# A change to a kernel

A Trainium2 kernel in raw Bass. Each change is traced through the code before it is run; then its result is given, and at the end why.

## The inputs

From the reference program:

~~~python
kernel_name = 'mk_vit_tower_d2_tok_img768_r4_24424e'
~~~

The reference program's inputs, by name, type and shape:

~~~text
x: float32 [64, 3, 64, 64]
L0_tok_ln_gamma: float32 [3840]
L0_tok_ln_beta: float32 [3840]
L0_tok_w: float32 [3840, 192]
L0_tok_b: float32 [192]
L0_attn_w_qkv: float32 [192, 576]
L0_attn_b_qkv: float32 [576]
L0_attn_scale: float32 [12]
L0_attn_w_proj: float32 [192, 192]
L0_attn_b_proj: float32 [192]
L0_ffn_gumbel_weights: float32 [3]
L0_ffn_n1l_g: float32 [192]
L0_ffn_n1l_b: float32 [192]
L0_ffn_n1s_g: float32 [192]
L0_ffn_n1s_b: float32 [192]
L0_ffn_w_qkv: float32 [192, 576]
L0_ffn_w_proj: float32 [192, 192]
L0_ffn_b_proj: float32 [192]
L0_ffn_n2l_g: float32 [192]
L0_ffn_n2l_b: float32 [192]
L0_ffn_n2s_g: float32 [192]
L0_ffn_n2s_b: float32 [192]
L0_ffn_w_fc1: float32 [192, 768]
L0_ffn_b_fc1: float32 [768]
L0_ffn_w_fc2: float32 [768, 192]
L0_ffn_b_fc2: float32 [192]
L1_attn_W_attn: float32 [576, 192]
L1_attn_W_out: float32 [192, 192]
L1_attn_lambda_q1: float32 [8]
L1_attn_lambda_k1: float32 [8]
L1_attn_lambda_q2: float32 [8]
L1_attn_lambda_k2: float32 [8]
L1_ffn_Wg: float32 [192, 4]
L1_ffn_bg: float32 [4]
L1_ffn_We: float32 [4, 192, 8]
L1_ffn_be: float32 [4, 8]
L1_ffn_W1: float32 [4, 8, 192, 768]
L1_ffn_b1: float32 [4, 8, 768]
L1_ffn_W2: float32 [4, 8, 768, 192]
L1_ffn_b2: float32 [4, 8, 192]
~~~

## The kernel

This version passes the check below. Parts that the changes do not touch are left out, as marked.

~~~python
from contextlib import ExitStack
import numpy as np
import concourse.bass as bass
from concourse import mybir
from concourse.alu_op_type import AluOpType as ALU
ACT = mybir.ActivationFunctionType
F32 = mybir.dt.float32
U32 = mybir.dt.uint32
I32 = mybir.dt.int32
F16 = mybir.dt.float16
AX_X = mybir.AxisListType.X
P = 128
B, NCH, IMG, PATCH = 64, 3, 64, 16
SIDE = IMG // PATCH
NTOK = SIDE * SIDE
TOK = B * NTOK
T = TOK // P
TB = P // NTOK
D = 192
# ... lines 20 to 25 left out
IB = B // 2
HID = 768
MC = HID // P
NSH = 5
NF = NCH * ((PATCH + 2) ** 2 - 4)
FC, FP = 8, P
# ... lines 32 to 37 left out
NE = G * E
EPS_LN, EPS_GATE = 1e-5, 1e-6
LAMBDA_INIT = 0.8 - 0.6 * float(np.exp(-0.3 * 12))
KSEL = KG * KE
SLOTS = TOK
W2N = MC * D + MC
AHEAD = 4
STAGE = 2
REST = D - P
W1N = HID + MC // 2 * P
ROWN = D + NE
MAXT = KSEL * T + NE
GROUPS = ((0, 4), (4, 8))
WEIGH = 4
FIRST = 16
CELL = E * E + E
PACK, PACKED = 3, (NE + 1) // 3
NEG = -1.0e30
def tower_order():
    return [
        ("tok", "T", 0), ("pixels", "T", (0, 6)), ("ln", "A", 0), ("put", "A", 0), ("xT", "A", 0), ("pixels", "T", (6, 8)), ("qk", "A", (0, 0)),
        ("tok", "T", 1), ("ln", "A", 1), ("qk", "A", (0, 1)), ("front", "A", (0, 0)), ("put", "A", 1), ("front", "A", (0, 1)), ("xT", "A", 1),
        ("back", "A", (0, 0)), ("qk", "A", (1, 0)), ("back", "A", (0, 1)), ("bias", "A", 0), ("V", "A", 0), ("av", "A", (0, 0)), ("V", "A", 1), ("gumbel", "B", 0), ("av", "A", (0, 1)),
        ("av", "A", (0, 2)), ("av", "A", (0, 3)), ("av", "A", (0, 4)), ("qk", "A", (1, 1)), ("av", "A", (0, 5)), ("ln", "z", 0),
        ("front", "A", (1, 0)), ("put", "z", 0), ("back", "A", (1, 0)), ("front", "A", (1, 1)), ("ln", "B", 0), ("back", "A", (1, 1)),
        ("put", "B", 0), ("av", "A", (1, 0)), ("xT", "B", 0), ("V", "B", 0), ("av", "A", (1, 1)), ("av", "A", (1, 2)), ("qk", "B", (0, 0)),
        ("qk", "B", (0, 1)), ("front", "B", (0, 0)), ("back", "B", (0, 0)), ("av", "A", (1, 3)), ("front", "B", (0, 1)), ("back", "B", (0, 1)),
        ("av", "A", (1, 4)), ("av", "B", (0, 0)), ("av", "A", (1, 5)), ("ln", "z", 1), ("av", "B", (0, 1)), ("put", "z", 1), ("ln", "B", 1),
        ("av", "B", (0, 2)), ("put", "B", 1), ("xT", "B", 1), ("av", "B", (0, 3)), ("av", "B", (0, 4)), ("qk", "B", (1, 0)), ("qk", "B", (1, 1)),
        ("front", "B", (1, 0)), ("av", "B", (0, 5)), ("ln", "M", 0), ("V", "B", 1), ("put", "M", 0), ("xT", "M", 0), ("back", "B", (1, 0)),
        ("lambda", "D", 0), ("front", "B", (1, 1)), ("back", "B", (1, 1)), ("fc1", "M", (0, 0, 3)), ("av", "B", (1, 0)), ("fc1", "M", (0, 1, 3)),
        ("av", "B", (1, 1)), ("fc2", "M", 0), ("fc2", "M", 1), ("ffn", "M", 0), ("ffn", "M", 1), ("fc2", "M", 2), ("ffn", "M", 2), ("fc2", "M", 3),
        ("av", "B", (1, 2)), ("ffn", "M", 3), ("av", "B", (1, 3)), ("ln", "D", 0), ("av", "B", (1, 4)), ("put", "D", 0), ("av", "B", (1, 5)),
        ("ln", "M", 1), ("put", "M", 1), ("xT", "D", 0), ("heads_in", "D", 0), ("xT", "M", 1), ("heads_in", "D", 1), ("fc1", "M", (1, 0, 2)),
        ("scores", "D", 0), ("probs", "D", 0), ("fc1", "M", (1, 0, 1)), ("heads_in", "D", 2), ("fc1", "M", (1, 0, 0)), ("scores", "D", 1),
        ("fc1", "M", (1, 1, 2)), ("heads_out", "D", 0), ("heads_proj", "D", 0), ("scores", "D", 2), ("heads_in", "D", 3), ("heads_add", "D", 0), ("fc1", "M", (1, 1, 1)),
        ("probs", "D", 1), ("probs", "D", 2), ("fc1", "M", (1, 1, 0)), ("scores", "D", 3),
        ("fc2", "M", 4), ("ffn", "M", 4), ("ln", "D", 1), ("heads_out", "D", 1), ("probs", "D", 3), ("put", "D", 1), ("xT", "D", 1), ("heads_proj", "D", 1),
        ("heads_in", "D", 4), ("heads_add", "D", 1), ("fc2", "M", 5), ("scores", "D", 4), ("ffn", "M", 5), ("ln", "D", 2), ("heads_out", "D", 2),
        ("probs", "D", 4), ("put", "D", 2), ("xT", "D", 2), ("heads_proj", "D", 2), ("heads_in", "D", 5), ("heads_add", "D", 2), ("fc2", "M", 6),
        ("scores", "D", 5), ("ffn", "M", 6), ("ln", "D", 3), ("heads_out", "D", 3), ("probs", "D", 5), ("put", "D", 3), ("xT", "D", 3),
        ("heads_proj", "D", 3), ("heads_in", "D", 6), ("heads_add", "D", 3), ("ln", "R", 0), ("fc2", "M", 7), ("scores", "D", 6), ("ffn", "M", 7),
        ("ln", "D", 4), ("heads_out", "D", 4), ("probs", "D", 6), ("put", "D", 4), ("xT", "D", 4), ("heads_proj", "D", 4),
# ... lines 81 to 88 stand in the diff
    order = [(c, i, j) for c in range(NCH) for i in range(-1, PATCH + 1) for j in range(-1, PATCH + 1)
             if not (i in (-1, PATCH) and j in (-1, PATCH))]
    moves = [(0, 0), (0, -1), (0, 1), (-1, 0), (1, 0)]
    rows = np.full((NSH, FC * FP), -1, np.int64)
    for f, (c, i, j) in enumerate(order):
        for v, (di, dj) in enumerate(moves):
            pi, pj = i - di, j - dj
            if 0 <= pi < PATCH and 0 <= pj < PATCH:
                rows[v, f] = (pi * PATCH + pj) * NSH * NCH + v * NCH + c
    return order, rows
def attended(n, s):
    return tuple(4 * n + s - d if 0 <= s - d < 4 else None for d in range(3))
def group(L, n):
    return (n + 3, n + 4) if L == "D" and n else GROUPS[n]
def repeat(ap, axis, n):
    ap = ap.unsqueeze(axis)
    shape = list(ap.shape)
    shape[axis] = n
    return ap.broadcast_to(shape)
def vit_tower(nc, a, out):
    ctx = ExitStack()
    with ctx:
        def sb(name, shape, dtype=F32):
            return ctx.enter_context(nc.sbuf_tensor(name, shape, dtype))
        normed_rows = nc.dram_tensor("normed_rows", (TOK + P, ROWN), F32, kind="Internal").ap()
        sems = {}
        def sem(name):
            if name not in sems:
                sems[name] = ctx.enter_context(nc.semaphore(name))
            return sems[name]
        ident = sb("ident", [P, P])
        ones = sb("ones", [P, P])
        blockmask = sb("blockmask", [P, TB])
        headmask = sb("headmask", [HC, QH])
        selfmask = sb("selfmask", [HC, NTOK])
        tri = sb("tri", [P, E * E])
        fold = sb("fold", [FP, 2 * NSH * FC + FC])
        gamma5 = fold[:, 0:NSH * FC].rearrange("p (v c) -> p v c", v=NSH)
        beta5 = fold[:, NSH * FC:2 * NSH * FC].rearrange("p (v c) -> p v c", v=NSH)
        cnt = fold[:, 2 * NSH * FC:]
        cnt_wide = sb("cnt_wide", [FP, FC, SQ])
        square_rows = sb("square_rows", [P, TOK // 4])
        minus_half = sb("minus_half", [P, T])
        tokb = sb("tokb", [1, D])
        bias = {name: sb(f"bias_{name}", [P, D]) for name in ("A", "B", "M", "BS", "MS")}
# ... lines 134 to 142 left out
        weights["D"] = sb("wqkvD", [HC, 2, 3 * D])
        wout = {L: sb(f"wout{L}", [HC, 2, D]) for L in "ABS"}
        wout["D"] = sb("woutD", [P, 2, D])
# ... lines 146 to 177 left out
        v_space = sb("v_space", [P, T * D + FC])
# ... lines 179 to 199 left out
        w5 = view(FP, NSH * FC * D).rearrange("p (c v n) -> p c v n", c=FC, v=NSH)
        xf, xsq = [], []
        for n in range(2):
            xf.append(view(FP, FC * HALF).rearrange("p (c t) -> p c t", c=FC))
            xsq.append(view(FP, FC * HALF).rearrange("p (c t) -> p c t", c=FC))
        weff = v_space[0:FP, :].rearrange("p (c n) -> p c n", c=FC)
# ... lines 206 to 208 left out
        beta_wide = zx[0:FP, T * D:T * D + ONPE * FC * SQ].rearrange("p (v c m) -> p v c m", v=ONPE, c=FC)
# ... lines 210 to 245 left out
        cT = view(NE, T * P).rearrange("p (t x) -> p t x", t=T)
# ... lines 247 to 295 left out
        def plan(step, L, n):
# ... lines 297 to 318 left out
                if q is not None:
                    use(5 + turn[L, q] % 2, L, "oT", q)
                if p is not None:
                    use(7, L, "proj", p)
            elif step == "bias":
                use(7, "bias")
            elif step == "fc1":
                half, part, i = n
                for m in range(3 * part, 3 * part + 3):
                    use(m % 3, "fc1", i, m)
            elif step == "fc2":
                use(n % 3 if n < 4 else n % 2, "fc2", n)
            elif step == "heads_in":
                use(4 + n % 2, L, "qk", n)
                use(6, L, "V", n)
            elif step == "heads_out":
                use(7, L, "oT", n)
            elif step == "heads_proj":
                use(3, L, "proj", n)
            elif step == "norm":
                for q in range(*GROUPS[n]):
                    use(q % 2, "R", "xT", q)
                use(2, "logit", n)
            elif step == "places":
                use(4, "place", n)
            elif step == "counts":
                use(4, "counts")
            elif step == "table":
                use(0, "table", 0)
                use(5, "table", 1)
            elif step == "cT":
                use(0, "cT", GROUPS[n][0])
            elif step == "begin":
                for q in range(*GROUPS[n], 2):
                    use(1 + q // 2 % 2, "y0", q)
        for entry in ORDER:
            plan(*entry)
        use(3, "landed")
        moe_base = list(used)
        lots = {}
        def load(eng, lot, dst, src):
            lots[lot] = lots.get(lot, 0) + 16
            eng.dma_start(dst, src).then_inc(sem(f"in_{lot}"), 16)
        LOT = {"fold": 16, "const": 16 * 4, "late": 16 * 6, "A": 16 * 2, "B": 16 * 2, "D": 16 * 2, "mlp": 16 * 2, "small": 16 * 10, "tokb": 16,
               "route": 16 * 2}
        def loaded(eng, lot):
            eng.wait_ge(sem(f"in_{lot}"), LOT[lot])
        halves = "(k p) n -> p k n"
        def load_expert(eng, u, e):
            one = bass.ds(e, 1)
            eng.dma_start(mo_w1[u], a["moe_w1"][one].rearrange("o p n -> p (o n)")).then_inc(sem(f"in_expert{u}"), 16)
            eng.dma_start(mo_w2[u], a["moe_w2"][one].rearrange("o p n -> p (o n)")).then_inc(sem(f"in_expert{u}"), 16)
        def expert_start(eng, e, least):
            return eng.value_load(starts[0:1, bass.ds(e, 1)], min_val=least, max_val=MAXT)
        block = ctx.enter_context(nc.Block())
        @block.sync
        def _(sp):
            load(sp, "fold", fold[:], a["fold"])
            for c in range(FC):
                sp.dma_start(w5[:, c], a["w5"][c]).then_inc(sem(f"in_filters{c}"), 16)
                sp.dma_start(xf[0][:, c], a["xf"][c, :, 0:HALF]).then_inc(sem(f"in_pixels{c}"), 16)
            load(sp, "tokb", tokb[:], a["tokb"])
            for c in range(FC):
                sp.dma_start(xf[1][:, c], a["xf"][c, :, HALF:TOK]).then_inc(sem(f"in_later{c}"), 16)
            load(sp, "const", ident[:], a["ident"])
            load(sp, "const", headmask[:], a["headmask"])
            load(sp, "const", selfmask[:], a["selfmask"])
            load(sp, "small", cols_sb[:], a["cols"])
            load(sp, "A", weights["A"][:], a["wqkvA"].rearrange(halves, p=HC))
            load(sp, "A", wout["A"][:], a["woutA"].rearrange(halves, p=HC))
            load(sp, "const", blockmask[:], a["blockmask"])
            load(sp, "small", gum[:, 0:3], a["gum"].broadcast_to([P, 3]))
            load(sp, "small", lamv[:], a["lamv"].broadcast_to([P, 4, 8]))
            load(sp, "small", b1_sb[:], a["b1"])
            for L in "ABM":
                load(sp, "small", bias[L][:], a[f"bias{L}"].broadcast_to([P, D]))
            load(sp, "small", b2all[:], a["moe_b2"])
            load(sp, "small", route[:], a["route"].broadcast_to([P, G + NE]))
            load(sp, "small", wr[:], a["wr"].rearrange(halves, p=HC))
            for L in "BD":
                load(sp, L, weights[L][:], a[f"wqkv{L}"].rearrange(halves, p=HC))
                load(sp, L, wout[L][:], a[f"wout{L}"].rearrange(halves, p=HC) if L == "B" else a["woutD"])
            for name, dst in (("tri", tri), ("slot1", slot1), ("prefix", prefix), ("steps", steps), ("numbers", numbers), ("iota", iota)):
                load(sp, "late", dst[:], a[name])
            load(sp, "mlp", w1, a["w1"].rearrange(halves, p=HC))
            load(sp, "mlp", w2[:], a["w2"].rearrange("(m p) n -> p m n", p=P))
            was_read(sp, "fc2", T - 1)
            for u in range(2):
                load_expert(sp, u, u)
            was_read(sp, "D", "proj", T - 1)
            for u in range(2, AHEAD):
                load_expert(sp, u, u)
            sp.wait_ge(sem("pad_ready"), 1)
            sp.dma_start(out[TOK:TOK + P, :], padrow[:, 0:D]).then_inc(sem("padding_begun"), 16)
            sp.dma_start(normed_rows[TOK:TOK + P, :], padrow).then_inc(sem("rows_stored"), 16)
            for g, (t0, t1) in enumerate(GROUPS):
                sp.wait_ge(sem("chosen"), g + 1)
                sp.dma_start(normed_rows[t0 * P:t1 * P, :].rearrange("(t p) n -> p t n", p=P), xrow[:, t0:t1, :]).then_inc(sem("rows_stored"), 16)
                for t in range(t0, t1):
                    was_read(sp, "y0", t - t % 2)
                    sp.dma_start(out[t * P:(t + 1) * P, :], y[:, t, :]).then_inc(sem("sums_begun"), 16)
            sp.wait_ge(sem("padding_begun"), 16)
            sp.wait_ge(sem("sums_begun"), 16 * T)
        COL = {"bqkA": 0, "n1l": 4, "n1s": 8, "n2l": 12, "n2s": 16, "scaleA": 20, "bvA": 22}
        @block.gpsimd
        def _(pool):
            step = [0]
            def link(ins):
# ... lines 427 to 433 left out
            def widen_count():
                loaded(pool, "fold")
# ... lines 436 to 441 left out
            def gumbel():
                loaded(pool, "small")
                loaded(pool, "B")
                loaded(pool, "mlp")
# ... lines 446 to 449 left out
                for p0, p1, k, c0, c1, g in ((0, KEEP[2], 0, 0, KEEP[2], 4), (KEEP[2], HC, 0, 0, KEEP[2], 3),
                                             (0, HC, 0, KEEP[2], KEEP[1], 3), (0, HC, 0, KEEP[1], D, 0),
                                             (0, HC, 1, 0, D, 0)):
                    times(wout["S"][p0:p1, k, c0:c1], wout["B"][p0:p1, k, c0:c1], g, p0, p1)
                for L in "BM":
                    for c0, c1, g in ((0, KEEP[2], 4), (KEEP[2], KEEP[1], 3), (KEEP[1], D, 0)):
                        times(bias[L + "S"][:, c0:c1], bias[L][:, c0:c1], g, 0, P)
# ... lines 457 to 469 left out
            def add_bias(L, n):
                if n == 0:
                    loaded(pool, "small")
                if L == "A":
                    pool.wait_ge(sem("bias_made"), 1)
                by = bias[L + "S"] if L in "BM" and n else bias[L]
                res = h if L == "A" else z
# ... lines 477 to 495 left out
            for step_name, L, n in ORDER:
                if step_name == "tok":
                    tok_rstd(n)
                elif step_name == "xT" and L == "A":
                    clear_values(n)
                    if n == 1:
                        loaded(pool, "late")
                        nc.gpsimd.tensor_copy(iota_wide[:], repeat(iota[:], 2, KSEL)).then_inc(sem("iota_widened"), 1)
                elif step_name == "ln":
                    ln_rstd(L, n)
                    if L == "R" and n == 0:
# ... lines 507 to 509 left out
                elif step_name == "V" and L == "A":
# ... lines 511 to 515 left out
            loaded(pool, "late")
# ... lines 517 to 568 left out
        def _(act):
            def square(n, c0, c1):
                for c in range(c0, c1):
# ... lines 572 to 576 left out
            loaded(act, "fold")
            nc.scalar.activation(beta_wide.rearrange("p v c m -> p (v c) m"), repeat(fold[:, NSH * FC:(NSH + ONPE) * FC], 2, SQ), ACT.Copy).then_inc(sem("beta_widened"), 1)
            square(0, 0, FC)
            square(1, 0, FC // 2)
# ... lines 581 to 583 left out
            square(1, FC // 2, FC)
            AFFINE = {"A": None, "B": (COL["n1l"], COL["n1s"]), "M": (COL["n2l"], COL["n2s"]), "D": None}
# ... lines 586 to 601 left out
            def transposed_rows(t0, t1):
                for t in range(t0, t1):
                    ps = filled(act, "R", "xT", t)
                    nc.scalar.activation(xT[:, :, t * P:(t + 1) * P], ps[0:HC, 0:2 * P].rearrange("p (k x) -> p k x", k=2), ACT.Copy).then_inc(free_of("R", "xT", t), 1)
# ... lines 606 to 610 left out
            def number_rows(t0, t1):
                for t in range(t0, t1):
                    act.wait_ge(sem("row_hot"), t + 1)
                    hot = row_hot[:, t, :, :].rearrange("p x k -> p (x k)")
                    nc.scalar.activation(hot, hot, ACT.Copy, scale=less_tok[:, t:t + 1]).then_inc(sem("row_numbers"), 1)
            def chosen_columns(t0, t1):
                ps = filled(act, "cT", t0)
                nc.scalar.activation(cT[:, t0:t1, :].rearrange("p t x -> p (t x)"), ps[0:NE, 0:(t1 - t0) * P], ACT.Copy).then_inc(free_of("cT", t0), 1)
# ... lines 619 to 622 left out
            def store_qk(L, n, f):
                for o in (f, 2 + f):
                    ps = filled(act, L, "qk", n, o)
                    if L == "A":
# ... lines 627 to 630 left out
            def store_v(L, n):
                for t in range(4 * n, 4 * n + 4):
                    ps = filled(act, L, "V", t)
                    v = ps[:, 0:D].rearrange("p (h q x) -> p h q x", q=2, x=HD)
                    if L == "A" and t == 4 * n:
# ... lines 636 to 638 left out
            def exps(L, n, f):
                if L == "A":
# ... lines 641 to 644 left out
                nc.scalar.activation(p, p, ACT.Exp, scale={"A": 1.0, "B": HD ** -0.5}[L]).then_inc(sem(f"{L}_exp"), 1)
# ... lines 646 to 674 left out
            loaded(act, "small")
            act.wait_ge(sem("ones_set"), 2)
            for step_name, L, n in ORDER:
# ... lines 678 to 702 left out
                elif step_name == "norm":
                    transposed_rows(*GROUPS[n])
                elif step_name == "gates":
                    gate_exps(n)
                elif step_name == "rows":
                    number_rows(*n)
                elif step_name == "cT":
                    chosen_columns(*GROUPS[n])
                elif step_name == "begin":
# ... lines 712 to 727 left out
                after = expert_start(act, e + 2, 1) if e + 2 <= NE else None
                expert(e, first, end)
                first, end = end, after
        @block.vector
        def _(dve):
            step = [0]
            def link(ins):
                step[0] += 1
                ins.then_inc(sem("dve_step"), 1)
                dve.wait_ge(sem("dve_step"), step[0])
            tt, ts, stt = nc.vector.tensor_tensor, nc.vector.tensor_scalar, nc.vector.scalar_tensor_tensor
            loaded(dve, "fold")
            nc.vector.tensor_copy(weff[:, :, D:D + 1], cnt.unsqueeze(2)).then_inc(sem("means_column"), 1)
            def beta_part(c):
                if c:
                    dve.wait_ge(sem("beta_step"), c)
                    ins = stt(out=betasum, in0=w5[:, c, ONPE, :], scalar=beta5[:, ONPE, c:c + 1], in1=betasum, op0=ALU.mult, op1=ALU.add)
                else:
                    ins = ts(out=betasum, in0=w5[:, c, ONPE, :], scalar1=beta5[:, ONPE, c:c + 1], scalar2=None, op0=ALU.mult)
                ins.then_inc(sem("beta_step"), 1)
            def fold_part(c):
                dve.wait_ge(sem("weff"), c + 1)
                if c:
                    dve.wait_ge(sem("fold_step"), c)
                    ins = tt(out=foldsum, in0=foldsum, in1=weff[:, c, 0:D], op=ALU.add)
                else:
                    ins = nc.vector.tensor_copy(foldsum, weff[:, c, 0:D])
                ins.then_inc(sem("fold_step"), 1)
            for c in range(FC):
                dve.wait_ge(sem(f"in_filters{c}"), 16)
                ins = ts(out=weff[:, c, 0:D], in0=w5[:, c, 0, :], scalar1=gamma5[:, 0, c:c + 1], scalar2=None, op0=ALU.mult)
                for v in range(NSH):
                    if v:
                        ins = stt(out=weff[:, c, 0:D], in0=w5[:, c, v, :], scalar=gamma5[:, v, c:c + 1], in1=weff[:, c, 0:D], op0=ALU.mult, op1=ALU.add)
                    step[0] += v < NSH - 1
                    ins.then_inc(sem("weff" if v == NSH - 1 else "dve_step"), 1)
                    if c and v == 0:
                        fold_part(c - 1)
                    if c and v == 2:
                        beta_part(c - 1)
                    if v < NSH - 1:
# ... lines 769 to 775 stand in the diff
                    filled(dve, "tok", 1)
                    nc.vector.tensor_copy(cbias[:], bank[0][:, 256:256 + D])
                    link(nc.vector.tensor_copy(colsum[:], bank[1][:, 256:256 + D]))
                s = slice(4 * n, 4 * n + 4)
                for t in range(4 * n, 4 * n + 4):
                    ps = filled(dve, "tok", t)
                    ins = nc.vector.tensor_copy(tokst[:, t, 0:2], ps[:, D:D + 2])
                link(ins)
                link(tt(out=tokst[:, s, 2:3], in0=tokst[:, s, 0:1], in1=tokst[:, s, 0:1], op=ALU.mult))
                link(tt(out=tokst[:, s, 2:3], in0=tokst[:, s, 1:2], in1=tokst[:, s, 2:3], op=ALU.subtract))
                ts(out=tokst[:, s, 2:3], in0=tokst[:, s, 2:3], scalar1=EPS_LN, scalar2=None, op0=ALU.add).then_inc(sem("tokvar"), 1)
                dve.wait_ge(sem("tokrstd"), n + 1)
                link(ts(out=tokst[:, s, 3:4], in0=tokst[:, s, 3:4], scalar1=-1.0, scalar2=None, op0=ALU.mult))
                for t in range(4 * n, 4 * n + 5):
                    if t < 4 * n + 4:
                        ps = bank[uses["tok", t][0]]
                        stt(out=tmpt[:, t % 2, :], in0=colsum[:], scalar=tokst[:, t, 0:1], in1=ps[:, 0:D], op0=ALU.mult, op1=ALU.subtract).then_inc(free_of("tok", t), 1)
                    if t > 4 * n:
                        q = t - 1
                        was_read(dve, "tok", q)
                        link(stt(out=h[:, q, :], in0=tmpt[:, q % 2, :], scalar=tokst[:, q, 3:4], in1=cbias[:], op0=ALU.mult, op1=ALU.add))
            ln = {}
            def ln_stats(L, n):
                src = h if L == "R" else STREAMS[L][0]
                t0, t1 = group(L, n)
                if L == "z":
                    was_read(dve, "A", "proj", 4 * n + 3)
                elif L == "B":
                    dve.wait_ge(sem("normed_z"), 4 * n + 4)
                elif L == "M":
                    was_read(dve, "B", "proj", 4 * n + 3)
                elif L == "R":
                    for t in range(t0, t1):
                        was_read(dve, "D", "proj", t)
                for t in range(t0, t1):
                    ins = nc.vector.bn_stats(out=stats[:, t, :], in_=src[:, t, :])
                link(ins)
                for t in range(t0, t1):
                    ins = nc.vector.bn_aggr(out=mv[:, t, :], in_=stats[:, t, :])
                ins.then_inc(sem("ln_stats"), 1)
                ln[L, n] = len(ln) + 1
            STREAMS = {"A": (h, xn), "z": (h, z), "B": (z, xn), "M": (z, xn), "D": (h, xn)}
# ... lines 818 to 829 left out
            def softmax_front(L, n, f):
# ... lines 831 to 833 left out
                if L == "A":
# ... lines 835 to 838 left out
                tt(out=p, in0=sc, in1=repeat(smx[:, f, :], 2, NTOK), op=ALU.subtract).then_inc(sem("A_shifted") if L == "A" else free_of(L, "score", n, f), 1)
# ... lines 840 to 845 left out
            def attend(L, n, s):
                res = {"A": h, "B": z}[L]
# ... lines 848 to 881 left out
            def choose_top(which, lg, R, n, k):
# ... lines 883 to 885 left out
                if which == "E":
                    cells = cmpa[:, 0:R * CELL]
# ... lines 888 to 898 left out
                else:
                    a4 = cmpa[:, 4 * G * CELL:4 * G * CELL + R * n * n].rearrange("p (r a b) -> p r a b", a=n, b=n)
# ... lines 901 to 903 left out
                    link(tt(out=a4, in0=a4, in1=repeat(least, 1, R), op=ALU.is_ge))
                link(nc.vector.reduce_sum(chosen, a4, AX_X))
                link(ts(out=chosen, in0=chosen, scalar1=float(k), scalar2=None, op0=ALU.is_lt))
            def top_gates(which, R, n, order):
# ... lines 908 to 914 left out
            def normalize_rows(n):
                dve.wait_ge(sem("ln_rstd"), ln["R", n])
# ... lines 917 to 919 left out
            def gates(g, t0, t1):
                R = t1 - t0
                if g == 0:
                    loaded(dve, "late")
# ... lines 924 to 926 left out
                lg = ps[:, 0:R * (G + NE)].rearrange("p (r e) -> p r e", r=R)
                tt(out=lgG[:, 0:R, :], in0=lg[:, :, 0:G], in1=repeat(route[:, 0:G], 1, R), op=ALU.add)
                tt(out=lgE.rearrange("p (r g) e -> p r (g e)", r=R), in0=lg[:, :, G:G + NE], in1=repeat(route[:, G:G + NE], 1, R), op=ALU.add).then_inc(free_of("logit", g), 1)
                was_read(dve, "logit", g)
                choose_top("E", lgE, R * G, E, KE)
                choose_top("G", lgG, R, G, KG)
                top_gates("E", R * G, E, 2 * g + 1)
                top_gates("G", R, G, 2 * g + 2)
                for name, dst in (("sel", sel[:, t0:t1, :]), ("d", xrow[:, t0:t1, D:ROWN])):
                    ins = tt(out=dst.rearrange("p r (g e) -> p r g e", g=G), in0=gview("E", name).rearrange("p (r g) e -> p r g e", r=R),
# ... lines 937 to 943 left out
            def slots(g, t0, t1):
                R = t1 - t0
                ps = filled(dve, "place", g)
                place = ps[:, 0:R * NE].rearrange("p (t e) -> p t e", t=R)
                mine = key[:, t0:t1, :]
                tt(out=mine, in0=place, in1=repeat(slot1[:], 1, R), op=ALU.add).then_inc(free_of("place", g), 1)
# ... lines 950 to 985 left out
            def number_tokens(part, c0, c1):
                ps = filled(dve, "table", part)
                link(ts(out=padding[:, c0:c1], in0=ps[:, 0:c1 - c0], scalar1=0.0, scalar2=numbers[:, 0:1], op0=ALU.is_equal, op1=ALU.mult))
                stt(out=table_u[:, c0:c1], in0=ps[:, 0:c1 - c0], scalar=float(TOK), in1=padding[:, c0:c1], op0=ALU.add, op1=ALU.add).then_inc(free_of("table", part), 1)
                was_read(dve, "table", part)
            def count_tiles():
                ps = filled(dve, "counts")
                nc.vector.tensor_copy(tiles_f[:, 0, :], ps[:, 0:NE]).then_inc(free_of("counts"), 1)
                was_read(dve, "counts")
# ... lines 995 to 997 left out
                link(nc.vector.tensor_tensor_scan(out=tiles_f[:, 2, :], data0=ones[:, 0:NE], data1=tiles_f[:, 1, :], initial=0.0, op0=ALU.mult, op1=ALU.add))
                link(nc.vector.tensor_copy(starts[:, 1:NE + 1], tiles_f[:, 2, :]))
                link(ts(out=odd, in0=starts[:, NE:NE + 1], scalar1=1, scalar2=None, op0=ALU.bitwise_and))
                link(stt(out=first_f[:, 0:NE], in0=tiles_f[:, 2, :], scalar=numbers[:, 0:1], in1=tiles_f[:, 1, :], op0=ALU.is_le, op1=ALU.mult))
                nc.vector.reduce_sum(first_f[:, NE:NE + 1], first_f[:, 0:NE], AX_X).then_inc(sem("first_tiles"), 1)
                link(tt(out=starts[:, NE:NE + 1], in0=starts[:, NE:NE + 1], in1=odd, op=ALU.add))
                link(ts(out=starts[:, NE + 1:NE + 2], in0=starts[:, NE:NE + 1], scalar1=1, scalar2=None, op0=ALU.logical_shift_right))
                nc.vector.memset(starts[:, 0:1], 0).then_inc(sem("table_ready"), 1)
            def head_scores(t):
                dve.wait_ge(sem("D_queries"), t + 1)
                ps = filled(dve, "D", "qk", t)
                q = qD[:, t, :].rearrange("p (h x) -> p h x", h=H)
                k = ps[:, D:2 * D].rearrange("p (h x) -> p h x", h=H)
                pr = prodS[t % 2].rearrange("p (a b x) -> p a b x", a=H, b=H)
                tt(out=pr, in0=repeat(k, 1, H), in1=repeat(q, 2, H), op=ALU.mult).then_inc(free_of("D", "qk", t), 1)
                was_read(dve, "D", "qk", t)
                sc, mx = scD[t % 3], mxD[t % 3]
                link(nc.vector.reduce_sum(sc.rearrange("p (s y) -> p y s", s=2), prodS[t % 2].rearrange("p (y s x) -> p y s x", s=2, x=HD // 2), AX_X))
                sc3 = sc.rearrange("p (s x) -> p s x", x=H)
                link(nc.vector.reduce_max(mx, sc3, AX_X))
                tt(out=sc3, in0=sc3, in1=repeat(mx, 2, H), op=ALU.subtract).then_inc(sem("D_shifted"), 1)
            def head_probs(q):
                sc, mx = scD[q % 3], mxD[q % 3]
                sc3 = sc.rearrange("p (s x) -> p s x", x=H)
                dve.wait_ge(sem("D_exp"), q + 1)
                link(nc.vector.reduce_sum(mx, sc3, AX_X))
                link(nc.vector.reciprocal(mx, mx))
                link(tt(out=mx, in0=mx, in1=headfac[:].rearrange("p s h -> p (s h)"), op=ALU.mult))
                link(tt(out=sc3, in0=sc3, in1=repeat(mx, 2, H), op=ALU.mult))
                if q >= 2:
                    dve.wait_ge(sem("D_weighed"), WEIGH * (q - 1))
                tt(out=peff[q % 2], in0=sc[:, 0:H * H], in1=sc[:, H * H:2 * H * H], op=ALU.add).then_inc(sem("D_probs"), 1)
            def add_heads(q):
                ps = filled(dve, "D", "proj", q)
                tt(out=h[:, q, :], in0=ps[:, 0:D], in1=h[:, q, :], op=ALU.add).then_inc(free_of("D", "proj", q), 1)
            for step_name, L, n in ORDER:
                if step_name == "tok":
                    tokenize(n)
                elif step_name == "ln":
                    ln_stats(L, n)
# ... lines 1038 to 1043 stand in the diff
                    loaded(dve, "small")
                    ps = filled(dve, "bias")
                    tt(out=bias["A"][:], in0=ps[:, 0:D], in1=bias["A"][:], op=ALU.add).then_inc(free_of("bias"), 1)
                    was_read(dve, "bias")
                    dve.sem_inc(sem("bias_made"), 1)
                elif step_name == "front":
                    softmax_front(L, *n)
                elif step_name == "back":
                    softmax_back(L, *n)
                elif step_name == "av":
                    attend(L, *n)
                elif step_name == "ffn":
                    add_ffn(n)
                elif step_name == "lambda":
                    find_lambda()
                elif step_name == "scores":
                    head_scores(n)
                elif step_name == "probs":
                    head_probs(n)
                elif step_name == "heads_add":
                    add_heads(n)
                elif step_name == "norm":
                    normalize_rows(n)
                elif step_name == "gates":
                    gates(n, *GROUPS[n])
                elif step_name == "slots":
                    slots(n, *GROUPS[n])
                elif step_name == "hot":
                    rows_hot(*n)
                elif step_name == "counts":
                    count_tiles()
                elif step_name == "table":
                    build_table()
            ps = filled(dve, "landed")
            nc.vector.tensor_copy(landed[:], ps[0:1, 0:P]).then_inc(free_of("landed"), 1)
            was_read(dve, "landed")
            link(nc.vector.tensor_copy(parity[:], iota[0:1, :]))
            link(ts(out=parity[:], in0=parity[:], scalar1=1, scalar2=None, op0=ALU.bitwise_and))
            link(tt(out=landed[:], in0=landed[:], in1=parity[:], op=ALU.add))
            link(ts(out=landed[:], in0=landed[:], scalar1=1, scalar2=None, op0=ALU.logical_shift_right))
# ... lines 1084 to 1119 left out
        def _(pe):
            mm = nc.tensor.matmul
            pe.wait_ge(sem("ones_set"), 2)
            def tokens(n, c):
                pe.wait_ge(sem("weff"), c + 1)
                pe.wait_ge(sem(f"in_later{c}" if n else f"in_pixels{c}"), 16)
                for t in range(*GROUPS[n]):
                    ps = claim("tok", t) if c == 0 else bank[t]
                    at = (t - 4 * n) * P
                    mm(ps[:, 0:D + 1], xf[n][:, c, at:at + P], weff[:, c, :], start=(c == 0), stop=(c == FC - 1))
            def squares(n, c):
                pe.wait_ge(sem("squares"), squared[n, c])
                for q in range(4):
                    ins = mm(bank[SQUARES[n]][q * SQ:(q + 1) * SQ, SQUARES_AT:SQUARES_AT + P], cnt_wide[:, c, :], xsq[n][:, c, q * P:(q + 1) * P],
                             start=(n == 0 and c == 0), stop=(c == FC - 1), skip_group_check=True)
                if c == FC - 1:
                    ins.then_inc(sem("square_sums"), 1)
            squared = {(0, c): c + 1 for c in range(FC)} | {(1, c): FC + c + 1 for c in range(FC)}
            def betas(c):
                pe.wait_ge(sem(f"in_filters{c}"), 16)
                for v in range(ONPE):
                    ins = mm(bank[BETAS][v * SQ:(v + 1) * SQ, 0:D], beta_wide[:, v, c, :], w5[:, c, v, :], start=(c == 0), stop=(c == FC - 1), skip_group_check=True)
                if c == FC - 1:
                    ins.then_inc(sem("beta_sums"), 1)
            def square_columns(n):
                pe.wait_ge(sem("square_rows"), n + 1)
                for t in range(*GROUPS[n]):
                    q = (t - 4 * n) * SQ
                    mm(bank[t][:, D + 1:D + 2], square_rows[q:q + 1, n * P:(n + 1) * P], ones[q:q + 1, 0:1], start=False, stop=True, skip_group_check=True).then_inc(full_of("tok", t), 1)
            def tokenize():
                pe.wait_ge(sem("means_column"), 1)
                pe.wait_ge(sem("cnt_widened"), 1)
                pe.wait_ge(sem("beta_widened"), 1)
                for c in range(FC):
                    betas(c)
                    squares(0, c)
                    tokens(0, c)
                loaded(pe, "tokb")
                mm(bank[0][:, 256:256 + D], ones[0:1, :], tokb[:], start=False, stop=False, skip_group_check=True)
                pe.wait_ge(sem("beta_step"), FC)
                mm(bank[0][:, 256:256 + D], ones[0:FP, :], betasum, start=False, stop=False, skip_group_check=True)
                pe.wait_ge(sem("fold_step"), FC)
                mm(bank[1][:, 256:256 + D], ones[0:FP, :], foldsum, start=False, stop=True, skip_group_check=True)
                pe.wait_ge(sem("beta_rows"), 1)
                mm(bank[0][:, 256:256 + D], ones[:], beta_rows, start=False, stop=True, skip_group_check=True)
                square_columns(0)
            def later_pixels(c0, c1):
                for c in range(c0, c1):
                    tokens(1, c)
                    squares(1, c)
                if c1 == FC:
                    loaded(pe, "const")
            def transposes(L, n):
                t0, t1 = group(L, n)
                for k in range(2):
                    ps = bank[uses[L, "xT", n, k][0]] if k and t1 - t0 == 1 else claim(L, "xT", n, k)
                    for t in range(t0, t1):
                        j = k if t1 - t0 == 1 else t - t0
                        if k == 0:
                            pe.wait_ge(sem(f"normed_{L}"), t + 1)
                        ins = nc.tensor.transpose(ps[0:HC, j * P:(j + 1) * P], xn[:, t, k * HC:(k + 1) * HC], ident[:])
                    ins.then_inc(full_of(L, "xT", n, k), 1)
            def queries_keys(L, n, f):
                W = weights[L]
                loaded(pe, L)
                for k in range(2):
                    was_read(pe, L, "xT", n, k)
                for o in (f, 2 + f):
                    ps = claim(L, "qk", n, o)
                    for k in range(2):
                        ins = mm(ps[0:HC, :], W[:, k, o * HC:(o + 1) * HC], xT[:, k, n * HALF:(n + 1) * HALF], start=(k == 0), stop=(k == 1))
                    ins.then_inc(full_of(L, "qk", n, o), 1)
            def values(L, n):
                W = weights[L]
                loaded(pe, L)
                for k in range(2):
                    was_read(pe, L, "xT", n, k)
                for t in range(4 * n, 4 * n + 4):
                    ps = claim(L, "V", t)
                    for k in range(2):
                        ins = mm(ps[:, 0:D], xT[:, k, t * P:(t + 1) * P], W[:, k, 2 * D:3 * D], start=(k == 0), stop=(k == 1))
                    ins.then_inc(full_of(L, "V", t), 1)
            def scores(L, n, f):
                pe.wait_ge(sem(f"{L}_spread"), 2 * n + f + 1)
                was_read(pe, L, "qk", n, 2 + f)
                ps = claim(L, "score", n, f)
                for b in range(IB):
                    for r in range(0, HC, QUAD):
                        ins = mm(ps[r:r + QUAD, b * NTOK:(b + 1) * NTOK], qbd[2 * n + f][r:r + QUAD, b, :, :].rearrange("p h i -> p (h i)"),
                                 qk[n][r:r + QUAD, 2 + f, b * NTOK:(b + 1) * NTOK], start=True, stop=True)
                ins.then_inc(full_of(L, "score", n, f), 1)
            def attend(L, n, s):
                t, q, p = attended(n, s)
                if t is not None:
                    pe.wait_ge(sem(f"{L}_probs"), 2 * n + 2)
                    ps = claim(L, "PT", t)
                    for f in range(2):
                        ins = nc.tensor.transpose(ps[:, f * HC:(f + 1) * HC], prob[n][:, f, s * P:(s + 1) * P], ident[0:HC, 0:HC])
# ... lines 1218 to 1227 left out
                if p is not None:
                    was_read(pe, L, "oT", p)
                    ps = claim(L, "proj", p)
                    wo = wout["S"] if L == "B" and n else wout[L]
                    if L == "B" and p == T // 2:
# ... lines 1233 to 1236 left out
            def make_bias():
                loaded(pe, "A")
                pe.wait_ge(sem("bias_wide"), 2)
                ps = claim("bias")
                for k in range(2):
                    ins = mm(ps[:, 0:D], value_bias[:, k, :], wout["A"][:, k, :], start=(k == 0), stop=(k == 1))
                ins.then_inc(full_of("bias"), 1)
            def hidden(n, part, i):
                for k in range(2):
                    was_read(pe, "M", "xT", n, k)
                if n == 0:
                    loaded(pe, "mlp")
# ... lines 1249 to 1269 left out
            def heads_in(t):
                loaded(pe, "D")
# ... lines 1272 to 1274 left out
                for name, c0, c1 in (("qk", 0, 2 * D), ("V", 2 * D, 3 * D)):
                    ps = claim("D", name, t)
                    for k in range(2):
                        ins = mm(ps[:, 0:c1 - c0], xT[:, k, t * P:(t + 1) * P], W[:, k, c0:c1], start=(k == 0), stop=(k == 1))
                    ins.then_inc(full_of("D", name, t), 1)
            def heads_out(q):
                pe.wait_ge(sem("D_weighed"), WEIGH * (q + 1))
                ps = claim("D", "oT", q)
                for b in range(H):
                    mm(ps[:, 0:P], prodV[q % 2][:, b * D:b * D + P], ident[:], start=(b == 0), stop=(b == H - 1))
                for b in range(H):
                    r = b % 2 * REST
                    ins = mm(ps[r:r + REST, P:2 * P], prodV[q % 2][:, b * D + P:(b + 1) * D], ident[:], start=(b < 2), stop=(b >= H - 2))
# ... lines 1288 to 1294 left out
            def logits(g, t0, t1):
                logit = claim("logit", g)
                for t in range(t0, t1 + 1):
                    if t < t1:
                        pe.wait_ge(sem("normed_R"), t + 1)
                        ps = claim("R", "xT", t)
                        for k in range(2):
                            ins = nc.tensor.transpose(ps[0:HC, k * P:(k + 1) * P], xrow[:, t, k * HC:(k + 1) * HC], ident[:])
                        ins.then_inc(full_of("R", "xT", t), 1)
                    if t > t0:
                        q = t - 1
                        was_read(pe, "R", "xT", q)
# ... lines 1307 to 1309 left out
            def places(g, t0, t1):
                if g == 0:
                    loaded(pe, "late")
# ... lines 1313 to 1316 left out
            def chosen_columns(t0, t1):
                pe.wait_ge(sem("chosen"), GROUPS.index((t0, t1)) + 1)
                ps = claim("cT", t0)
                for t in range(t0, t1):
                    ins = nc.tensor.transpose(ps[0:NE, (t - t0) * P:(t - t0 + 1) * P], xrow[:, t, D:ROWN], ident[:])
                ins.then_inc(full_of("cT", t0), 1)
            def sums_begin(t0, t1):
                was_read(pe, "cT", t0)
                for t in range(t0, t1, 2):
# ... lines 1326 to 1328 left out
                    mm(ps[:, 0:2 * D], ident[:], h[:, t:t + 2, :].rearrange("p t d -> p (t d)"), start=True, stop=False)
                    for q in range(2):
                        ins = mm(ps[:, q * D:(q + 1) * D], cT[:, t + q, :], b2all[:], start=False, stop=(q == 1))
# ... lines 1332 to 1334 left out
            for step_name, L, n in ORDER:
# ... lines 1336 to 1363 left out
                elif step_name == "norm":
                    logits(n, *GROUPS[n])
                elif step_name == "places":
                    places(n, *GROUPS[n])
                elif step_name == "counts":
                    mm(claim("counts")[:, 0:NE], ones[:], earlier[:, T, :], start=True, stop=True).then_inc(full_of("counts"), 1)
# ... lines 1370 to 1384 left out
                elif step_name == "cT":
                    chosen_columns(*GROUPS[n])
                elif step_name == "begin":
# ... lines 1388 to 1390 left out
            mm(ps[0:1, 0:P], first_f[:, NE:NE + 1], ident[:], start=True, stop=True).then_inc(full_of("landed"), 1)
            def transpose_rows(i):
                pe.wait_ge(sem("rows_staged"), i + 1)
                for k in range(2):
                    ins = nc.tensor.transpose(bank[1][:, k * P:(k + 1) * P], mo_x[:, k * P:(k + 1) * P], ident[:])
# ... lines 1396 to 1427 left out
        for k, v in lots.items():
            assert v == LOT[k], (k, v)
def kernel(**inputs):
# ... lines 1431 to 1434 left out
    order, rows = pixel_layout()
    padded = np.pad(i["x"], ((0, 0), (0, 0), (1, 1), (1, 1)))
    xf = np.zeros((FC * FP, B, SIDE, SIDE), f32)
    for f, (c, r, w) in enumerate(order):
        xf[f] = padded[:, c, r + 1:r + 1 + IMG:PATCH, w + 1:w + 1 + IMG:PATCH][:, :SIDE, :SIDE]
    xf = xf.reshape(FC, FP, TOK)
    def by_shift(a):
        a = np.concatenate([a, np.zeros((1,) + a.shape[1:], a.dtype)])
        return a[rows]
    w5 = by_shift(i["L0_tok_w"]).reshape(NSH, FC, FP, D).transpose(1, 2, 0, 3)
    arr = {
        "xf": xf, "w5": w5,
        "fold": np.concatenate([by_shift(i["L0_tok_ln_gamma"]), by_shift(i["L0_tok_ln_beta"]), ((rows >= 0).sum(0) / NPATCH).astype(f32)[None]]
                               ).reshape(2 * NSH + 1, FC, FP).transpose(2, 0, 1).reshape(FP, 2 * NSH * FC + FC),
        "ident": np.eye(P, dtype=f32),
# ... lines 1450 to 1474 left out
    arr["tokb"] = i["L0_tok_b"][None]
    for name, b in (("A", i["L0_attn_b_proj"]), ("B", i["L0_ffn_b_proj"]), ("M", i["L0_ffn_b_fc2"])):
# ... lines 1477 to 1492 left out
    return r.results[0]["out_0_dram"][:TOK].reshape(B, NTOK, D)
~~~

## The check

Each version is built for the chip and then run in the instruction-level simulator with its race detector on. The run must end, and the outputs must be finite and agree with the reference within bounds. A version can fail by a data race, a semaphore race, a deadlock, NaN or inf, wrong values, a read of memory that it has not written, or a refusal by the build. The simulator fills memory that was never written with NaN and refuses most reads of bytes that still belong to an earlier tile.

## Change 1, to the kernel above

~~~diff
--- before.py
+++ after.py
@@ -81,8 +81,8 @@
         ("heads_in", "D", 7), ("heads_add", "D", 4), ("norm", "R", 0), ("scores", "D", 7), ("heads_out", "D", 5), ("heads_proj", "D", 5),
         ("heads_add", "D", 5), ("heads_out", "D", 6), ("heads_proj", "D", 6), ("probs", "D", 7), ("gates", "R", 0), ("heads_out", "D", 7),
         ("heads_proj", "D", 7), ("heads_add", "D", 6), ("heads_add", "D", 7), ("ln", "R", 1),
-        ("cT", "R", 0), ("places", "R", 0), ("slots", "R", 0), ("norm", "R", 1), ("hot", "R", (0, 2)), ("gates", "R", 1), ("begin", "R", 0),
-        ("rows", "R", (0, 2)), ("places", "R", 1), ("hot", "R", (2, 4)), ("rows", "R", (2, 4)), ("slots", "R", 1), ("counts", "R", 0),
+        ("cT", "R", 0), ("places", "R", 0), ("slots", "R", 0), ("norm", "R", 1), ("hot", "R", (0, 4)), ("gates", "R", 1), ("begin", "R", 0),
+        ("rows", "R", (0, 4)), ("places", "R", 1), ("slots", "R", 1), ("counts", "R", 0),
         ("cT", "R", 1), ("rows", "R", (4, 8)), ("begin", "R", 1), ("table", "R", 0),
     ]
 def pixel_layout():
@@ -769,7 +769,6 @@
                         dve.wait_ge(sem("dve_step"), step[0])
             beta_part(FC - 1)
             fold_part(FC - 1)
-            loaded(dve, "const")
             def tokenize(n):
                 if n == 0:
                     filled(dve, "tok", 0)
@@ -1038,6 +1037,7 @@
                 elif step_name == "put":
                     layernorm(L, n)
                 elif step_name == "qk":
+                    loaded(dve, "const")
                     loaded(dve, "small")
                     spread(L, *n)
                 elif step_name == "bias":
~~~

### Trace

1. Hunks in order.
 - Hunk 1 edits ORDER: `("hot","R",(0,2))` and `(2,4)` become `(0,4)` before `gates R 1`; `rows (0,2)` and `(2,4)` become `rows (0,4)` before `places R 1`. Touched: `row_hot`, semaphores `row_hot` and `row_numbers`, and the four queues that walk ORDER.
 - Hunk 2 removes `loaded(dve, "const")`, which stood before the Vector queue's ORDER loop. Touched: semaphore `in_const` (threshold 64), buffers `ident`, `headmask`, `selfmask`, `blockmask`.
 - Hunk 3 adds the same wait to each `qk` step on the Vector queue, ahead of `spread`.

2. Hunk 1, counting. ScalarE runs `act.wait_ge(sem("row_hot"), t + 1)` in `number_rows`. For `rows (0,4)`, t = 0, 1, 2, 3 gives thresholds 1, 2, 3, 4. `hot (0,4)` covers the same four indices in the same order, and `rows (4,8)` continues at 5 to 8. The body of `rows_hot` is left out, but its total range is unchanged.

3. Hunk 1, does it close a cycle? On VectorE, `hot (0,4)` follows `slots R 0`, so t = 2 and 3 have their source before they run. On ScalarE, `rows (0,4)` waits for work that VectorE issues ahead of `gates R 1`. `places R 1` on TensorE comes after `gates R 1` in both lists. No printed wait in `hot (0,4)` or `rows (0,4)` points at a later step. TensorE's own `table` branch (in lines 1370 to 1384) is left out, as is the storage behind `row_hot`, so a scratch overlap for t = 2 and 3 across `gates R 1` cannot be judged either way.

4. Hunk 3, the semaphore. `load(sp, "const", ...)` occurs four times (ident, headmask, selfmask, blockmask), so `in_const` ends at 64 and `LOT["const"]` is `16 * 4`. The wait asks for the full sum, so no partial mix of increments can meet it. The first `qk` gets it before `spread`; later ones find it already met. Direct Vector readers of the masks: the steps ahead of the first `qk` are `tok 0`, `ln A 0` and `put A 0`. The printed `tokenize` reads `colsum`, `cbias`, `tokst` and banks; `ln_stats` reads `h`. The `layernorm` body is left out. On printed lines VectorE itself loses nothing.

5. Hunk 2, who else leaned on the removed wait? TensorE reads `ident` first in `transposes("A", 0)`: `nc.tensor.transpose(ps[0:HC, j * P:(j + 1) * P], xn[:, t, k * HC:(k + 1) * HC], ident[:])`. TensorE's only printed wait on `const` is in `later_pixels`: `if c1 == FC: loaded(pe, "const")`. ORDER begins `tok 0, pixels (0,6), ln A 0, put A 0, xT A 0, pixels (6,8), qk A (0,0)`. So `later_pixels(0, 6)` has c1 = 6, not FC = 8, and skips the wait; `xT A 0` runs next; only `pixels (6,8)` waits. The first transposes therefore precede TensorE's own wait.

6. Is `ident` ordered some other way? `transposes` waits `pe.wait_ge(sem(f"normed_{L}"), t + 1)`, thresholds 1 to 4 for the first group. Before the change, VectorE passed `in_const >= 64` ahead of `tokenize(0)`, so `h`, the statistics, and hence `normed_A` came after the identity had landed. That chain carried the order transitively. Now VectorE reaches the `const` wait only at `qk A (0,0)`, after `put A 0`.

7. Other links into that transpose. `claim` concerns bank release. TensorE's earlier waits are `ones_set`, `weff`, `in_pixels{c}`, `in_later0` to `in_later5`, `tokb`, `beta_step`, `fold_step`, `beta_rows` and `square_rows`: none is `const`. ScalarE's printed waits before its ORDER loop are `fold` and `small`. `ident` is issued on the sync queue after all `xf[1]` loads, but an earlier DMA's completion says nothing: the Trainium skill's DMA page states that completion is not FIFO per issuing engine and that only the full semaphore count means the data has landed. So waiting on `in_later5` does not order `ident`. The `xT` branch of TensorE's loop lies in omitted lines 1336 to 1363, and no printed line shows a wait there.

8. Which symptom? The identity may well have landed by the time four tiles are normalised, so values could come out right. What remains is a DMA write to `ident` and a TensorE read of it with no semaphore path between them. That holds on every schedule, and the race detector looks for exactly that.

9. Weighing. Hunk 1 balances on its counts, and hunk 3 is sound for the Vector readers. Hunk 2 takes away the only printed ordering between the `ident` load and the `xT A 0` transposes, early in the kernel and before anything in hunk 1 is reached. A read of unwritten bytes is possible only if the DMA is late; the unordered access is the firmer fault. The forecast is a data race on `ident`.

Verdict before the run: it fails with a data race (chance of passing: 9 in 100).

### Result

The version failed with a data race.

~~~text
RaceCondition: Single-core race (core 0)
READ(ident) without proper synchronization with prior op WRITE(ident) that updates in_const to 16, but this READ only waited on in_const >= 0. The prior op is SDMA packets on HWDGE queue of SP (qSPDynamicHW) engines 0,1,2,3,4,5,6,7,8,9,10,11,12,13,14,15 (#26 on engine 0).
Prior Instruction I-78 :  SP DMACopy out=[dt.float32@ident_set:[[128, 128], [1, 128]]] in=[dt.float32@in_ident_dram_set:[[128, 128], [1, 128]]] queue=qSPDynamicHW mode=Copy oob_is_err=True cce_op=AluOpType.bypass single_packet=False ant_dge_precooked=True  update:S[in_const]+=16
Current Instruction I-3948 :  PE Matmult wait:S[normed_A]>=1 out=[dt.float32@bank0_set:[[512, 96], [1, 128]]] in=[dt.float32@ident_set:[[128, 128], [1, 128]], dt.float32@zx_set+1536:[[3072, 128], [1, 96]]] start_tensor_calc=True stop_tensor_calc=True is_transpose=True tile_size=(128, 128) tile_position=(0, 0) 
~~~

## Trying a fix

Steps 5 to 7 found this. I-78 is the `ident` load, the first of four toward 64 on `in_const`; I-3948 is a `xT A 0` transpose, holding only `normed_A` >= 1 and no count of `in_const`. TensorE needs its own full wait there.

~~~diff
--- before.py
+++ after.py
@@ -1171,4 +1171,5 @@
                     loaded(pe, "const")
             def transposes(L, n):
+                loaded(pe, "const")
                 t0, t1 = group(L, n)
                 for k in range(2):
~~~

Every call of `transposes` now waits for `in_const` >= 64, the sum of all four loads, before reading `ident`. The sync queue issues those loads with no earlier wait, so no cycle arises, and later waits are already met. TensorE's other readers of `ident` come later in its queue. The remaining risk is a hidden overlap for rows 2 and 3 of `hot (0,4)` across `gates R 1`, or a left-out mask reader ahead of `spread`. Chance of passing: 81 in 100.

The patched version passed the check.

The run confirms that the full `const` wait in `transposes` cures the race; the patched version was not run on a chip. The wait also covers `headmask`, `selfmask` and `blockmask`, which these transposes do not read, because the four loads share one semaphore and only its full count shows that `ident` has landed. "TensorE needs its own full wait there" is too strict: a VectorE wait ahead of `put A 0` would also do if, as is likely, the left-out layernorm body raises `normed_A`. Hunk 1 passed only together with the rest.

## Why change 1 failed

The deciding rule is on the Trainium skill's DMA page: only the full count on the completion semaphore means that the data has landed. Before the change, VectorE's full `const` wait ahead of its ORDER loop protected the transposes, because `normed_A` followed it. The layernorm body that raises `normed_A` is left out, so that link is likely rather than read. A chip could multiply by stale bytes if the load is late.

The trace in hindsight. The verdict before the run was right. Steps 5 and 6 decided it and hold.

Step 7 has two incomplete lists. "TensorE's earlier waits are" omits `means_column`, `cnt_widened`, `beta_widened`, `in_filters{c}` and `squares`. "ScalarE's printed waits before its ORDER loop are `fold` and `small`" omits `ones_set`. None is `const`, so the conclusion stands. Step 8's "by the time four tiles are normalised" takes too late a moment: the first transpose needs `normed_A` only at 1, as step 6 lists. Step 4's list of what the printed `tokenize` reads omits `tmpt`, which is no mask.

Steps 2, 3, 4, 6 and 7 rest partly on left-out bodies. The result settles step 7's doubt about the omitted `xT` branch: no wait on `in_const` there. Hunk 1's scratch doubt is not settled by the failure, but the patched version leaves hunk 1 in place and passed the same check, so no such fault showed.

To carry over. When a wait for a loaded constant is removed from one queue or moved later on it, list every other queue that reads any buffer of that load group and check whether its order came only through that queue's later semaphores.
